# Four-layer graph network with layer norms, pipelined over pairs of graphs

A Trainium2 kernel in raw Bass, and a series of changes to it. Each change is traced through the code, then its result is given.

The kernel runs steps `t` from 0 to `PAIRS + LAYERS - 2`, and in step `t` layer `l` works on pair `t - l`, a pair being `P` rows that hold two graphs. The sync engine loads inputs and stores outputs, the tensor engine does matmuls and transposes into PSUM banks, and the scalar and vector engines split results into a high and a low `F32R` part, so that each product is three matmul passes. The Pool engine adds some biases and computes `rstd` from `var_eps`. Each engine runs its own `body`, and semaphores alone order them: `st.now(l)` is layer `l`'s count including this step, and `st.before(l)` is the count without it. Buffers such as `x1`, `x2`, `x3` and `x0_in` exist once, so each rewrite has to wait for the last reader.

## The inputs

The reference program's inputs, by name, type and shape:

~~~text
x: float32 [128, 64, 512]
adj: float32 [128, 64, 64]
L0_gnn_Wv: float32 [512, 512]
L0_gnn_bv: float32 [512]
L0_gnn_aw: float32 [1024, 1]
L0_gnn_ab: float32 [1]
L0_gnn_Wk: float32 [3, 512, 512]
L0_gnn_bk: float32 [3, 512]
L1_gnn_W1: float32 [512, 512]
L1_gnn_b1: float32 [512]
L1_gnn_W2: float32 [512, 512]
L1_gnn_b2: float32 [512]
L1_gnn_W3: float32 [512, 512]
L1_gnn_b3: float32 [512]
L2_gnn_Wq_w: float32 [512, 512]
L2_gnn_Wq_b: float32 [512]
L2_gnn_Wk_w: float32 [512, 512]
L2_gnn_Wk_b: float32 [512]
L2_gnn_Wv_w: float32 [512, 512]
L2_gnn_Wv_b: float32 [512]
L3_gnn_W_qk: float32 [128, 512]
L3_gnn_W_v: float32 [512, 512]
~~~

## The kernel

This version passes the check below. Parts that the changes do not touch are left out, as marked.

~~~python
from contextlib import ExitStack
import concourse.bass as bass
from concourse import mybir
F32 = mybir.dt.float32
F32R = mybir.dt.float32r
ALU = mybir.AluOpType
ACT = mybir.ActivationFunctionType
AX = mybir.AxisListType
H, L = 0, 1
PASSES = ((H, H), (H, L), (L, H))
P = 128
LAYERS = 4
LN_EPS = 1e-5
ROWSUM_EPS = 1e-12
SLOPE = 0.2
def wait(eng, sem, count):
    if isinstance(count, int) and count <= 0:
        return
    eng.wait_ge(sem, count)
def build(nc, x, adj, Wv0, bv0, aw0, ab0, Wk0, bk0, W1, b1, W2, b2, W3, b3,
          Wq2, bq2, Wk2, bk2, Wv2, bv2, Wqk3, Wv3, out):
    graphs, N, D = x.shape
    C = D // P
    PAIRS = graphs * N // P
    E3 = Wqk3.shape[0] // 2
    SCALE3 = float(E3) ** -0.5
    HALVES = (slice(0, N), slice(N, P))
# ... lines 28 to 32 left out
    with ExitStack() as ctx:
        def sb(name, shape, dt=F32):
            return ctx.enter_context(nc.sbuf_tensor(name, shape, dt))
        def sem(name):
            return ctx.enter_context(nc.semaphore(name))
        EDGE = ROW = 2
# ... lines 39 to 47 left out
        with ExitStack() as early:
            aw_all, bv_all, *bias_hops = (early.enter_context(nc.sbuf_tensor(n, [P, w, D], F32)) for n, w in
# ... lines 50 to 58 left out
        def col(n=1):
            used_cols[0] += n
            return cols[:, used_cols[0] - n:used_cols[0]]
# ... lines 62 to 67 left out
        SLOTS = 5
        with ExitStack() as staging:
            def stage(name, shape, dt=F32):
                return staging.enter_context(nc.sbuf_tensor(name, shape, dt))
# ... lines 72 to 92 left out
        adj_blocks = sb("adj_blocks", [P, 2, P])
        adjT = sb("adjT", [P, 2, 2, P], F32R)
        x2 = sb("x2", [P, D])
        x2T = sb("x2T", [P, 2, C, P], F32R)
        value2 = sb("value2", [P, 2, D], F32R)
        adj2 = sb("adj2", [P, N])
        attn2 = sb("attn2", [P, N])
        probs2 = sb("probs2", [P, P])
        probs2T = sb("probs2T", [P, 2, P], F32R)
        x3 = sb("x3", [P, D])
        x3T = sb("x3T", [P, 2, C, P], F32R)
        query2T = x3T
        q3 = sb("q3", [P, E3])
        k3 = sb("k3", [P, 2, E3], F32R)
        sum_of = [x0_res, x1, x2, x3]
        norm_of = [x0_res, x2, x3, x0_in]
        edge_i = col()
        rowsum0, inv0 = col(), col()
        rowbias2 = col()
        rowsum2, inv2 = col(), col()
        w3, max3, exp3, sum3, inv3, gate3 = col(), col(), col(), col(), col(), col()
        stats = [col(6) for _ in range(LAYERS)]
        moments = [col(2) for _ in range(LAYERS)]
        var_eps = [col() for _ in range(LAYERS)]
        rstd = [col() for _ in range(LAYERS)]
        shift = {l: col() for l in (0, 3)}
        SETUP_GROUPS = C + 3 + 2 * C + 1
        BANK = 512
        bank = [ctx.enter_context(nc.psum_tensor(f"bank{i}", [P, BANK], F32)) for i in range(4)]
        pair_a = ctx.enter_context(nc.psum_tensor("pair_a", [P, 2 * BANK], F32))
        pair_b = ctx.enter_context(nc.psum_tensor("pair_b", [P, 2 * BANK], F32))
        hop1_ps, mid_ps, turn_ps, gcn_ps = (b[:] for b in bank)
        banks = [b[:] for b in bank] + [pair_a[:, 0:BANK], pair_a[:, BANK:], pair_b[:, 0:BANK], pair_b[:, BANK:]]
        LEAD_A, LEAD_B = D // 2, (D + 2 * E3) // 2
# ... lines 127 to 138 left out
        VECTORS = 6
        s_bias_loaded = sem("bias_loaded")
        BIASES = 7
# ... lines 142 to 144 left out
        PLAIN_SLOT = ((3, 16), (4, 16), (2, 32), (3, 32), (4, 32), (2, 48))
        ON_POOL = 2
# ... lines 147 to 173 left out
        class Step:
            def __init__(self, t):
                self.t = t
            def on(self, layer):
                return not isinstance(self.t, int) or 0 <= self.t - layer < PAIRS
            def now(self, layer):
                n = self.t - layer + 1
                return max(0, min(n, PAIRS)) if isinstance(n, int) else n
            def before(self, layer):
                n = self.t - layer
                return max(0, min(n, PAIRS)) if isinstance(n, int) else n
            def pair_follows(self):
                return not isinstance(self.t, int) or self.t < PAIRS - 1
            def blocks_follow(self):
                return not isinstance(self.t, int) or self.t < PAIRS + LAYERS - 2
        def run_steps(eng, body):
            for t in range(LAYERS):
                body(Step(t))
            with eng.Fori(LAYERS, PAIRS - 1) as t:
                body(Step(t))
            for t in range(PAIRS - 1, PAIRS + LAYERS - 1):
                body(Step(t))
        block = ctx.enter_context(nc.Block())
        @block.sync
        def _(sp):
# ... lines 199 to 202 left out
            def load(i):
                w, slot, free, count = matrices[i]
                if free is not None:
                    sp.wait_ge(free, count)
                dst = raw[slot][:, 0, :] if w.shape[0] == P else raw[slot][:]
                src = w if w.shape[0] == P else w.rearrange("(c p) n -> p c n", p=P)
                sp.dma_start(dst, src).then_inc(s_slot[slot], 16)
# ... lines 210 to 215 left out
            def row(v):
                return v.rearrange("(a n) -> a n", a=1)
# ... lines 218 to 224 left out
            for dst, b in ((bias_hop[:], bk0[0]), (bias_hops[0][:, 0, :], bk0[1]), (bias_hops[1][:, 0, :], bk0[2]), (bias_gcn1[:], b1),
                           (bias_gcn2[:], b2), (bias_gcn3[:], b3), (bias_v2[:], bv2)):
                sp.dma_start(dst, row(b).broadcast_to([P, D])).then_inc(s_bias_loaded, 16)
            sp.dma_start(x0_in[:], x_pairs[0]).then_inc(s["x0_loaded"], 16)
            sp.dma_start(adj0[:], adj_pairs[0]).then_inc(s["adj0_loaded"], 16)
            for i in range(4, len(matrices)):
                load(i)
            sp.wait_ge(s_setup_dve, 1)
            sp.wait_ge(s_pool_lo, ON_POOL)
            sp.wait_ge(s_group, SETUP_GROUPS)
            sp.wait_ge(s_pool_const, 3)
            def body(st):
                t = st.t
                nxt = Step(t + 1)
                if st.blocks_follow():
                    wait(sp, s["adjT_mm"], t)
                    for slot, layer in ((0, 1), (1, 3)):
                        if nxt.on(layer):
                            for g in range(2):
                                sp.dma_start(adj_blocks[HALVES[g], slot, HALVES[g]],
                                             adj_graphs[t + 1 - layer, g]).then_inc(s["blocks_loaded"], 16)
                if st.pair_follows():
                    wait(sp, s["x0T_mm"], st.now(0))
                    wait(sp, s["out_stored"], 16 * st.before(3))
                    sp.dma_start(x0_in[:], x_pairs[t + 1]).then_inc(s["x0_loaded"], 16)
                    wait(sp, s["alpha0"], st.now(0))
                    sp.dma_start(adj0[:], adj_pairs[t + 1]).then_inc(s["adj0_loaded"], 16)
                if nxt.on(2):
                    wait(sp, s["attn2"], st.now(2))
                    sp.dma_start(adj2[:], adj_pairs[t - 1]).then_inc(s["adj2_loaded"], 16)
                if st.on(0):
                    wait(sp, s["turn1_mm"], 3 * st.now(1))
                    wait(sp, s["x1_bias"], st.now(1))
                    wait(sp, s["queryT_mm"], st.now(2))
                    sp.dma_start(x0_res[:], x_pairs[t]).then_inc(s["res_loaded"], 16)
                if st.on(3):
                    sp.wait_ge(s_x[3], st.now(3))
                    sp.dma_start(out_pairs[t - 3], norm_of[3][:]).then_inc(s["out_stored"], 16)
            run_steps(sp, body)
            sp.wait_ge(s["out_stored"], 16 * PAIRS)
        @block.gpsimd
        def _(pool):
            nc.gpsimd.memset(ident[:], 0.0).then_inc(s_pool_const, 1)
            pool.wait_ge(s_pool_const, 1)
            nc.gpsimd.affine_select(out=ident[:], in_=ident[:], compare_op=ALU.not_equal, fill=1.0,
                                    base=0, pattern=[[-1, P]], channel_multiplier=1).then_inc(s_pool_const, 1)
            nc.gpsimd.memset(minus_half, -0.5)
            for i in range(len(plain) - ON_POOL, len(plain)):
                w = plain[i]
                pool.wait_ge(s_plain_hi, i + 1)
                nc.gpsimd.tensor_tensor(w[:, L, :, 0:D], raw[PLAIN_SLOT[i][0]][:], w[:, H, :, 0:D].bitcast(F32),
                                        ALU.subtract).then_inc(s_pool_lo, 1)
            pool.wait_ge(s_setup_dve, 1)
            pool.wait_ge(s_pool_lo, ON_POOL)
            pool.wait_ge(s_group, SETUP_GROUPS)
            nc.gpsimd.memset(trans0[:], 0.0)
            nc.gpsimd.memset(probs2[:], 0.0)
            nc.gpsimd.memset(adj_blocks[:], 0.0).then_inc(s_pool_const, 1)
            pool.wait_ge(s_bias_loaded, 16 * BIASES)
            def inv_std(layer, count):
                pool.wait_ge(s_vareps[layer], count)
                nc.gpsimd.tensor_tensor(rstd[layer], var_eps[layer], minus_half, ALU.pow).then_inc(s_rstd[layer], 1)
            def body(st):
                n0, n1, n2, n3 = (st.now(l) for l in range(LAYERS))
                if st.on(1):
                    pool.wait_ge(s_x[0], n1)
                    wait(pool, s_x[1], st.before(1))
                    nc.gpsimd.tensor_tensor(x1[:], x0_res[:], bias_gcn3[:], ALU.add).then_inc(s["x1_bias"], 1)
                if st.on(2):
                    pool.wait_ge(s["x2T_mm"], n2)
                    nc.gpsimd.tensor_tensor(x2[:], x2[:], bias_v2[:], ALU.add).then_inc(s["x2_bias"], 1)
                for layer, count in ((3, n3), (2, n2), (0, n0), (1, n1)):
                    if st.on(layer):
                        inv_std(layer, count)
            run_steps(pool, body)
        def blocks_wait(eng, st):
            if isinstance(st.t, int):
                loads = 2 * (min(st.t + 1, PAIRS) + max(0, min(st.t - 1, PAIRS)))
            else:
                loads = 2 * (2 * st.t)
            eng.wait_ge(s["blocks_loaded"], 16 * loads)
        @block.tensor
        def _(pe):
            mm = nc.tensor.matmul
            group = [0]
            def begin():
                if group[0] >= 8:
                    pe.wait_ge(s_group_out, group[0] - 7)
                if group[0] == 7:
                    pe.wait_ge(s_edge_used, 1)
                group[0] += 1
                return banks[(group[0] - 1) % 8]
# ... lines 317 to 356 left out
            def turn(dst, src):
                for c in range(C):
                    last = nc.tensor.transpose(dst[:, c * P:(c + 1) * P], src[:, c * P:(c + 1) * P], ident[:])
                return last
            def rows_times(dst, xT, w, chunks=range(C), stop=True):
                for c in chunks:
                    for i, (a, b) in enumerate(PASSES):
                        last = mm(dst, xT[:, a, c, :], w[:, b, c, :], start=c == 0 and i == 0,
                                  stop=stop and c == C - 1 and i == 2)
                return last
            def rows_times_wide(dst, xT, w, lead, stop=True):
                for c in range(C):
                    for i, (a, b) in enumerate(PASSES):
                        for part in (slice(0, lead), slice(lead, dst.shape[1])):
                            last = mm(dst[:, part], xT[:, a, c, :], w[:, b, c, part], start=c == 0 and i == 0,
                                      stop=stop and c == C - 1 and i == 2)
                return last
            def mix(dst, mT, y, start=True, stop=True):
                for i, (a, b) in enumerate(PASSES):
                    last = mm(dst, mT[a], y[:, b], start=start and i == 0, stop=stop and i == 2)
                return last
            def high_low(t):
                return [t[:, H], t[:, L]]
            def support(count, w):
                pe.wait_ge(s["feat_hi"], count)
                pe.wait_ge(s["feat_lo"], count)
                rows_times(gcn_ps, feat1, w).then_inc(s["support_mm"], 1)
            def aggregate(count):
                pe.wait_ge(s["node_hi"], count)
                pe.wait_ge(s["node_lo"], count)
                mix(gcn_ps, [adjT[:, a, 0, :] for a in (H, L)], node1).then_inc(s["gcn_mm"], 1)
            def turn_hidden(count):
                pe.wait_ge(s["hidden1"], count)
                turn(gcn_ps, hidden1).then_inc(s["turn1_mm"], 1)
            def turn_x0(count):
                pe.wait_ge(s["x0_loaded"], 16 * count)
                turn(turn_ps, x0_in).then_inc(s["x0T_mm"], 1)
            def begin_hop1(count):
                pe.wait_ge(s["x0T_hi"], count)
                pe.wait_ge(s["x0T_lo"], count)
                rows_times(hop1_ps, x0T, w_hop1, chunks=range(C - 1), stop=False)
            def body(st):
# ... lines 399 to 403 left out
                if three:
                    pe.wait_ge(s_x[2], n3)
                    wait(pe, s["x0T_lo"], n0)
                    turn(turn_ps, x3).then_inc(s["x3T_mm"], 1)
                if one:
                    pe.wait_ge(s_x[0], n1)
                    wait(pe, s_sum[1], p1)
                    turn(gcn_ps, x0_res).then_inc(s["turn1_mm"], 1)
                if zero:
                    wait(pe, s["adjT_lo"], st.t)
                    wait(pe, s["exp2"], p2)
                    rows_times_wide(wide_a, x0T, w_hop2, LEAD_A).then_inc(s["hop2_mm"], 1)
                if two:
                    pe.wait_ge(s_x[1], n2)
                    wait(pe, s_sum[0], p0)
                    turn(mid_ps, x2).then_inc(s["x2T_mm"], 1)
                if one:
                    support(3 * p1 + 1, w_gcn1)
# ... lines 422 to 426 left out
                if three:
                    pe.wait_ge(s["x3T_hi"], n3)
                    pe.wait_ge(s["x3T_lo"], n3)
                    wait(pe, s_sum[2], p2)
                    rows_times_wide(wide_b, x3T, w_v3, LEAD_B).then_inc(s["value3_mm"], 1)
                if one:
                    aggregate(3 * p1 + 1)
# ... lines 434 to 441 left out
                if three:
# ... lines 443 to 445 left out
                    mm(nbr3_ps, adjT[:, H, 1, :], k3[:], start=True, stop=False)
                    mm(nbr3_ps[:, 0, :], adjT[:, L, 1, :], k3[:, H], start=False, stop=True).then_inc(s["nbr3_mm"], 1)
                if zero:
                    pe.wait_ge(s["trans0"], n0)
                    wait(pe, s["x3T_lo"], n3)
                    nc.tensor.transpose(turn_ps[:, 0:P], trans0[:], ident[:]).then_inc(s["trans0T_mm"], 1)
                if two:
                    rows_times(mid_ps, x2T, w_v2).then_inc(s["value_mm"], 1)
                if three:
                    pe.wait_ge(s["diag3"], n3)
# ... lines 456 to 462 left out
                if zero:
                    pe.wait_ge(s["trans0T_hi"], n0)
                    pe.wait_ge(s["trans0T_lo"], n0)
                    pe.wait_ge(s["y2_hi"], n0)
                    mix(hop1_ps, high_low(trans0T), hop_y, start=False).then_inc(s["hop12_mm"], 1)
                if zero:
                    wait(pe, s_sum[0], p0)
                    wait(pe, s["value_hi"], n2)
                    wait(pe, s["value_lo"], n2)
                    rows_times(mid_ps, x0T, w_hop0, chunks=range(1), stop=False)
                if one:
                    aggregate(3 * p1 + 2)
                if two:
                    pe.wait_ge(s["queryT_hi"], n2)
                    pe.wait_ge(s["queryT_lo"], n2)
                    for c in range(C):
                        mm(scores_ps, query2T[:, H, c, :], x2T[:, :, c, :], start=c == 0, stop=False)
                        last = mm(scores_ps[:, 0, :], query2T[:, L, c, :], x2T[:, H, c, :], start=False, stop=c == C - 1)
                    last.then_inc(s["scores_mm"], 1)
                if zero:
                    rows_times(mid_ps, x0T, w_hop0, chunks=range(1, 2), stop=False)
                if one:
                    turn_hidden(2 * p1 + 2)
                if zero:
                    rows_times(mid_ps, x0T, w_hop0, chunks=range(2, C), stop=False).then_inc(s["hop0_mm"], 1)
                if two:
                    pe.wait_ge(s["probs2"], n2)
                    wait(pe, s["trans0T_lo"], n0)
                    wait(pe, s["x3T_lo"], n3)
                    nc.tensor.transpose(turn_ps[:, 0:P], probs2[:], ident[:]).then_inc(s["probs2T_mm"], 1)
                if zero:
                    pe.wait_ge(s["y1_hi"], n0)
                    pe.wait_ge(s["y1_lo"], n0)
                    mix(mid_ps, high_low(trans0T), hop_y, start=False).then_inc(s["hop_mm"], 1)
                if st.blocks_follow():
                    blocks_wait(pe, st)
                    wait(pe, s["queryT_lo"], n2)
                    wait(pe, s["y2_lo"], n0)
                    wait(pe, s["adjT_lo"], st.t)
                    for slot in range(2):
# ... lines 503 to 509 left out
                if two:
                    pe.wait_ge(s["probs2T_hi"], n2)
                    pe.wait_ge(s["probs2T_lo"], n2)
                    pe.wait_ge(s["value_lo"], n2)
                    wait(pe, s_sum[3], n3)
                    wait(pe, s_sum[2], p2)
                    mix(mix_ps, high_low(probs2T), value2).then_inc(s["mix_mm"], 1)
                if one:
# ... lines 518 to 526 left out
        def _(act):
            def copy(dst, src):
                return nc.scalar.activation(dst, src, ACT.Copy)
# ... lines 530 to 547 left out
            act.wait_ge(s_pool_lo, ON_POOL)
            def chunks(ps):
                return ps.rearrange("p (c n) -> p c n", c=C)
            def high(dst, src, ready, ready_count, done):
                act.wait_ge(ready, ready_count)
                copy(dst, src).then_inc(done, 1)
            def turn_x0(count):
                act.wait_ge(s["x0T_mm"], count)
                wait(act, s["hop0_mm"], count - 1)
                copy(x0T[:, H], chunks(turn_ps)).then_inc(s["x0T_hi"], 1)
            def feat_high(count, function=ACT.Relu):
                wait(act, s["support_mm"], count - 1)
                act.wait_ge(s["turn1_mm"], count)
                nc.scalar.activation(feat1[:, H], chunks(gcn_ps), function).then_inc(s["feat_hi"], 1)
            def normalise(l, count):
                act.wait_ge(s_shift[l], count)
                nc.scalar.activation(norm_of[l][:], sum_of[l][:], ACT.Identity, bias=shift[l], scale=rstd[l]) \
                    .then_inc(s_x[l], 1)
            def node_high(count):
                wait(act, s["gcn_mm"], count - 1)
                high(node1[:, H], gcn_ps, s["support_mm"], count, s["node_hi"])
            def body(st):
# ... lines 570 to 588 left out
                if three:
                    wait(act, s["w3"], p3)
                    act.wait_ge(s["value3_mm"], n3)
                    copy(q3[:], wide_b[:, D:D + E3]).then_inc(s["q3"], 1)
                    wait(act, s["nbr3_mm"], p3)
                    copy(k3[:, H], wide_b[:, D + E3:]).then_inc(s["k3_hi"], 1)
                if one:
                    feat_high(3 * p1 + 2)
# ... lines 597 to 607 left out
                if one:
                    node_high(3 * p1 + 2)
                if two:
                    wait(act, s["value3_mm"], n3)
                    high(query2T[:, H], chunks(queryT_ps), s["queryT_mm"], n2, s["queryT_hi"])
                if zero:
                    high(hop_y[:, H], hop1_ps, s["hop12_mm"], n0, s["y1_hi"])
                if two:
                    act.wait_ge(s["scores2"], n2)
                    nc.scalar.activation(attn2[:], attn2[:], ACT.Exp, bias=rowbias2).then_inc(s["exp2"], 1)
                if one:
                    feat_high(3 * p1 + 3)
                if two:
                    wait(act, s["mix_mm"], p2)
                    high(probs2T[:, H], turn_ps[:, 0:P], s["probs2T_mm"], n2, s["probs2T_hi"])
                if st.pair_follows():
                    turn_x0(st.t + 2)
                if one:
                    node_high(3 * p1 + 3)
                if three:
                    if st.pair_follows():
                        act.wait_ge(s["x0T_mm"], st.t + 2)
                    wait(act, s["out_stored"], 16 * p3)
                    normalise(3, n3)
                if zero:
                    normalise(0, n0)
                if st.blocks_follow():
                    wait(act, s["gcn_mm"], 3 * n1)
                    wait(act, s["nbr3_mm"], n3)
                    act.wait_ge(s["adjT_mm"], st.t + 1)
                    copy(adjT[:, H], adjT_ps.rearrange("p (a n) -> p a n", a=2)).then_inc(s["adjT_hi"], 1)
            turn_x0(1)
            run_steps(act, body)
        @block.vector
        def _(dve):
            setup_step = [0]
            def link(ins):
                setup_step[0] += 1
                ins.then_inc(s_dve_setup, 1)
                dve.wait_ge(s_dve_setup, setup_step[0])
# ... lines 648 to 657 left out
            link(ve.tensor_tensor_reduce(out=junk[:, 0:C], in0=bq_col[:], in1=bk_col[:], scale=1.0, scalar=0.0,
                                         op0=ALU.mult, op1=ALU.add, accum_out=sums[:, 0:1]))
            ve.tensor_tensor(node_ident[:], ident[:, 0:N], ident[:, N:P], ALU.add).then_inc(s_small_ready, 1)
            for a in range(2):
                last = ve.tensor_tensor_reduce(out=junk, in0=bv_all[:, 0, :], in1=aw_all[:, a, :], scale=1.0, scalar=0.0,
# ... lines 663 to 714 left out
            dve.wait_ge(s_pool_lo, ON_POOL)
            def chunks(ps):
                return ps.rearrange("p (c n) -> p c n", c=C)
            def low(dst, src, high, hi_done, hi_count, done):
                dve.wait_ge(hi_done, hi_count)
                ve.tensor_tensor(dst, src, high.bitcast(F32), ALU.subtract).then_inc(done, 1)
            def feat_low(count):
                dve.wait_ge(s["feat_hi"], count)
                ve.scalar_tensor_tensor(out=feat1[:, L], in0=chunks(gcn_ps), scalar=0.0, in1=feat1[:, H].bitcast(F32),
                                        op0=ALU.max, op1=ALU.subtract).then_inc(s["feat_lo"], 1)
            def hidden(gcn_count, bias, query_count):
                dve.wait_ge(s["gcn_mm"], gcn_count)
                wait(dve, s["turn1_mm"], gcn_count)
                wait(dve, s["queryT_mm"], query_count)
                ve.tensor_tensor(hidden1[:], gcn_ps, bias[:], ALU.add).then_inc(s["hidden1"], 1)
            def node_low(count):
                low(node1[:, L], gcn_ps, node1[:, H], s["node_hi"], count, s["node_lo"])
            def diagonal_blocks(dst, src, scale, done):
                for g in HALVES:
                    last = ve.tensor_scalar(dst[g, g], src[g, :], scale[g, :], None, ALU.mult)
                last.then_inc(done, 1)
            def statistics(l, count):
                dve.wait_ge(s_sum[l], count)
                ve.bn_stats(stats[l], sum_of[l][:]).then_inc(s_stats[l], 1)
            def moments_of(l):
                ve.bn_aggr(moments[l], stats[l]).then_inc(s_moments[l], 1)
            def add_eps(l, count):
                dve.wait_ge(s_moments[l], count)
                ve.tensor_scalar(var_eps[l], moments[l][:, 1:2], LN_EPS, None, ALU.add).then_inc(s_vareps[l], 1)
            def normalise(l, count):
                dve.wait_ge(s_rstd[l], count)
                ve.tensor_scalar(norm_of[l][:], sum_of[l][:], moments[l][:, 0:1], rstd[l], ALU.subtract, ALU.mult) \
                    .then_inc(s_x[l], 1)
            def shift_of(l, count):
                dve.wait_ge(s_rstd[l], count)
                ve.scalar_tensor_tensor(out=shift[l], in0=moments[l][:, 0:1], scalar=-1.0, in1=rstd[l],
                                        op0=ALU.mult, op1=ALU.mult).then_inc(s_shift[l], 1)
            def turn_x0(count):
                wait(dve, s["hop0_mm"], count - 1)
                low(x0T[:, L], chunks(turn_ps), x0T[:, H], s["x0T_hi"], count, s["x0T_lo"])
            def body(st):
# ... lines 756 to 762 left out
                if zero:
                    low(hop_y[:, L], wide_a[:, 0:D], hop_y[:, H], s["y2_hi"], n0, s["y2_lo"])
                    wait(dve, s["edge_bc_mm"], p0)
                    wait(dve, s["w3_bc_mm"], p3)
                    ve.tensor_scalar(diag0[:], node_ident[:], wide_a[:, D:D + 1], None, ALU.mult) \
                        .then_inc(s["diag0"], 1)
                    ve.tensor_tensor(edge_i, wide_a[:, D + 1:D + 2], edge_const, ALU.add).then_inc(s["edge_i"], 1)
                if two:
                    low(x2T[:, L], chunks(mid_ps), x2T[:, H], s["x2T_hi"], n2, s["x2T_lo"])
                if one:
                    node_low(3 * p1 + 1)
                if zero:
                    dve.wait_ge(s["edge_bc_mm"], n0)
                    dve.wait_ge(s["edge_i"], n0)
                    wait(dve, s["exp3_all"], p3)
                    ve.tensor_scalar(edge0[:], edge_bc_ps, edge_i, None, ALU.add).then_inc(s["edge_sum"], 1)
                    dve.wait_ge(s["edge_sum"], n0)
                    ve.scalar_tensor_tensor(out=edge0[:], in0=edge0[:], scalar=SLOPE, in1=edge0[:], op0=ALU.mult,
# ... lines 781 to 783 left out
                    ve.tensor_tensor_reduce(out=edge0[:], in0=edge0[:], in1=adj0[:], scale=1.0, scalar=0.0,
                                            op0=ALU.mult, op1=ALU.add, accum_out=rowsum0).then_inc(s["alpha0"], 1)
                    dve.wait_ge(s["alpha0"], n0)
                    ve.tensor_scalar(rowsum0, rowsum0, ROWSUM_EPS, None, ALU.add).then_inc(s["den0"], 1)
                    dve.wait_ge(s["den0"], n0)
                    ve.reciprocal(inv0, rowsum0).then_inc(s["inv0"], 1)
# ... lines 790 to 797 left out
                if two:
                    dve.wait_ge(s["query_mm"], n2)
                    wait(dve, s["exp2"], p2)
                    ve.tensor_tensor(rowbias2, wide_a[:, D:D + 1], row_const, ALU.add).then_inc(s["rowbias2"], 1)
                if one:
                    feat_low(3 * p1 + 2)
                if three:
                    dve.wait_ge(s["nbr3_mm"], n3)
                    dve.wait_ge(s["q3"], n3)
                    wait(dve, s["trans0"], n0)
                    wait(dve, s["exp3_all"], p3)
                    wait(dve, s["exp3"], p3)
                    wait(dve, s["w3_bc_mm"], p3)
                    wait(dve, s["edge_bc_mm"], n0)
                    q_twice = q3[:].rearrange("p (a n) -> p a n", a=1).broadcast_to([P, 2, E3])
                    ve.tensor_tensor_reduce(out=work3[:], in0=q_twice, in1=nbr3_ps, scale=SCALE3, scalar=0.0,
                                            op0=ALU.mult, op1=ALU.add, accum_out=w3).then_inc(s["w3"], 1)
                    dve.wait_ge(s["w3"], n3)
                    ve.tensor_scalar(diag3[:], node_ident[:], w3, None, ALU.mult).then_inc(s["diag3"], 1)
                if zero:
                    low(trans0T[:, L], turn_ps[:, 0:P], trans0T[:, H], s["trans0T_hi"], n0, s["trans0T_lo"])
                if two:
                    wait(dve, s["turn1_mm"], 3 * p1 + 2 if one else 3 * n1)
                    ve.tensor_tensor(query2[:], wide_a[:, 0:D], bias_key2[:], ALU.add).then_inc(s["query2"], 1)
                if two:
                    low(value2[:, L], mid_ps, value2[:, H], s["value_hi"], n2, s["value_lo"])
                if three:
                    dve.wait_ge(s["w3_bc_mm"], n3)
                    ve.reduce_max(max3, w3_bc_ps, AX.X).then_inc(s["max3"], 1)
                    dve.wait_ge(s["max3"], n3)
                    ve.tensor_scalar(max3, max3, -1.0, None, ALU.mult).then_inc(s["neg3"], 1)
                if one:
                    node_low(3 * p1 + 2)
                if two:
                    low(query2T[:, L], chunks(queryT_ps), query2T[:, H], s["queryT_hi"], n2, s["queryT_lo"])
                if one:
                    hidden(3 * p1 + 2, bias_gcn2, n2)
                if two:
                    dve.wait_ge(s["scores_mm"], n2)
                    wait(dve, s["probs2"], p2)
                    for g in HALVES:
                        last = ve.tensor_reduce(attn2[g, :], scores_ps[g, :, g].rearrange("p a n -> p n a"), AX.X, ALU.add)
                    last.then_inc(s["scores2"], 1)
                if zero:
                    low(hop_y[:, L], hop1_ps, hop_y[:, H], s["y1_hi"], n0, s["y1_lo"])
                if three:
                    dve.wait_ge(s["exp3_all"], n3)
                    ve.reciprocal(inv3, sum3).then_inc(s["inv3"], 1)
                    dve.wait_ge(s["inv3"], n3)
                    dve.wait_ge(s["exp3"], n3)
                    ve.tensor_tensor(gate3, exp3, inv3, ALU.mult).then_inc(s["gate3"], 1)
                if two:
                    dve.wait_ge(s["exp2"], n2)
                    dve.wait_ge(s["adj2_loaded"], 16 * n2)
                    ve.tensor_tensor_reduce(out=attn2[:], in0=attn2[:], in1=adj2[:], scale=1.0, scalar=0.0,
                                            op0=ALU.mult, op1=ALU.add, accum_out=rowsum2).then_inc(s["attn2"], 1)
                    dve.wait_ge(s["attn2"], n2)
                    ve.reciprocal(inv2, rowsum2).then_inc(s["inv2"], 1)
                    dve.wait_ge(s["inv2"], n2)
                    wait(dve, s["probs2T_mm"], p2)
                    diagonal_blocks(probs2, attn2, inv2, s["probs2"])
                if three:
                    dve.wait_ge(s["gate3"], n3)
                    dve.wait_ge(s["value3_mm"], n3)
                    ve.scalar_tensor_tensor(out=x3[:], in0=wide_b[:, 0:D], scalar=gate3, in1=x3[:], op0=ALU.mult,
                                            op1=ALU.add).then_inc(s_sum[3], 1)
                if two:
                    low(probs2T[:, L], turn_ps[:, 0:P], probs2T[:, H], s["probs2T_hi"], n2, s["probs2T_lo"])
                if three:
                    statistics(3, n3)
                if one:
                    feat_low(3 * p1 + 3)
                if three:
                    dve.wait_ge(s_stats[3], n3)
                    ve.memset(pad, 0.0)
                    moments_of(3)
# ... lines 874 to 876 left out
                if zero:
                    dve.wait_ge(s["hop_mm"], n0)
                    ve.tensor_tensor(mid_ps, mid_ps, bias_hop[:], ALU.add).then_inc(s["hop_bias"], 1)
                if two:
                    dve.wait_ge(s["mix_mm"], n2)
                    dve.wait_ge(s["x2_bias"], n2)
                    ve.tensor_tensor(x2[:], mix_ps, x2[:], ALU.add).then_inc(s_sum[2], 1)
                if zero:
                    dve.wait_ge(s["hop_bias"], n0)
                    dve.wait_ge(s["res_loaded"], 16 * n0)
                    ve.scalar_tensor_tensor(out=x0_res[:], in0=mid_ps, scalar=0.0, in1=x0_res[:], op0=ALU.max,
                                            op1=ALU.add).then_inc(s_sum[0], 1)
                if three:
                    shift_of(3, n3)
                if two:
                    statistics(2, n2)
                if zero:
                    statistics(0, n0)
                if one:
                    node_low(3 * p1 + 3)
                if two:
                    dve.wait_ge(s_stats[2], n2)
                if zero:
                    dve.wait_ge(s_stats[0], n0)
                if zero or two:
                    ve.memset(pad, 0.0)
                if two:
                    moments_of(2)
                if zero:
                    moments_of(0)
                if two:
                    add_eps(2, n2)
                if zero:
                    add_eps(0, n0)
                if two:
                    wait(dve, s_x[3], n3)
                    normalise(2, n2)
                if zero:
                    shift_of(0, n0)
                if one:
                    dve.wait_ge(s["gcn_mm"], 3 * n1)
                    dve.wait_ge(s["x1_bias"], n1)
                    ve.tensor_tensor(x1[:], gcn_ps, x1[:], ALU.add).then_inc(s_sum[1], 1)
                if st.blocks_follow():
                    low(adjT[:, L], adjT_ps.rearrange("p (a n) -> p a n", a=2), adjT[:, H],
                        s["adjT_hi"], st.t + 1, s["adjT_lo"])
                if one:
                    statistics(1, n1)
                    dve.wait_ge(s_stats[1], n1)
                    ve.memset(pad, 0.0)
                    moments_of(1)
                    add_eps(1, n1)
                    wait(dve, s_x[2], n2)
                    normalise(1, n1)
            turn_x0(1)
            run_steps(dve, body)
_INS = ['x', 'adj', 'L0_gnn_Wv', 'L0_gnn_bv', 'L0_gnn_aw', 'L0_gnn_ab', 'L0_gnn_Wk', 'L0_gnn_bk',
        'L1_gnn_W1', 'L1_gnn_b1', 'L1_gnn_W2', 'L1_gnn_b2', 'L1_gnn_W3', 'L1_gnn_b3',
        'L2_gnn_Wq_w', 'L2_gnn_Wq_b', 'L2_gnn_Wk_w', 'L2_gnn_Wk_b', 'L2_gnn_Wv_w', 'L2_gnn_Wv_b',
        'L3_gnn_W_qk', 'L3_gnn_W_v']
def kernel(**inputs):
    import numpy as _np
    import concourse.bacc as _bacc
    from concourse import mybir as _mybir
    from concourse.bass_utils import run_bass_kernel_spmd as _run
    nc = _bacc.Bacc("TRN2", target_bir_lowering=False, num_devices=1)
    arrays, args = {}, []
    for name in _INS:
        a = _np.ascontiguousarray(inputs[name])
        arrays[f"in_{name}_dram"] = a
        args.append(nc.dram_tensor(f"in_{name}_dram", a.shape, _mybir.dt.from_np(a.dtype), kind="ExternalInput").ap())
    args.append(nc.dram_tensor("out_0_dram", inputs["x"].shape, _mybir.dt.float32, kind="ExternalOutput").ap())
# ... lines 949 to 952 left out
~~~

## The check

Each version is built for the chip and then run in the instruction-level simulator with its race detector on. The run must end, and the outputs must be finite and agree with the reference within bounds. A version can fail by a data race (a PSUM bank conflict among them), a semaphore race, a deadlock, NaN or inf, wrong values, a read of memory that it has not written, or a refusal by the build. The simulator fills memory that was never written with NaN and refuses most reads of bytes that still belong to an earlier tile.

## Change 1, to the kernel above

~~~diff
--- before.py
+++ after.py
@@ -846,11 +846,25 @@
                     dve.wait_ge(s["inv3"], n3)
                     dve.wait_ge(s["exp3"], n3)
                     ve.tensor_tensor(gate3, exp3, inv3, ALU.mult).then_inc(s["gate3"], 1)
+                if three:
+                    dve.wait_ge(s["gate3"], n3)
+                    dve.wait_ge(s["value3_mm"], n3)
+                    ve.scalar_tensor_tensor(out=x3[:], in0=wide_b[:, 0:D], scalar=gate3, in1=x3[:], op0=ALU.mult,
+                                            op1=ALU.add).then_inc(s_sum[3], 1)
+                    statistics(3, n3)
                 if two:
                     dve.wait_ge(s["exp2"], n2)
                     dve.wait_ge(s["adj2_loaded"], 16 * n2)
+                    if three:
+                        dve.wait_ge(s_stats[3], n3)
                     ve.tensor_tensor_reduce(out=attn2[:], in0=attn2[:], in1=adj2[:], scale=1.0, scalar=0.0,
                                             op0=ALU.mult, op1=ALU.add, accum_out=rowsum2).then_inc(s["attn2"], 1)
+                if three:
+                    if not two:
+                        dve.wait_ge(s_stats[3], n3)
+                    moments_of(3)
+                    add_eps(3, n3)
+                if two:
                     dve.wait_ge(s["attn2"], n2)
                     ve.reciprocal(inv2, rowsum2).then_inc(s["inv2"], 1)
                     dve.wait_ge(s["inv2"], n2)
~~~

The change inserts, around the `attn2` reduction on the vector engine, a block that adds the gated value to `x3`, takes its statistics and calls `moments_of(3)` and `add_eps(3, n3)`; it deletes no line. Two things are to be checked: whether `bn_aggr` reads `stats[3]` only after `bn_stats` has finished, and whether `x3` takes the gated value and `s_sum[3]` rises exactly once per pair.

The inserted `statistics(3, n3)` issues `bn_stats` with `then_inc(s_stats[3], 1)`. With `two`, `dve.wait_ge(s_stats[3], n3)` stands before the `attn2` reduction; without it, the `if not two:` branch waits before `moments_of(3)`. In step 3 `n3` is 1 and that `bn_stats` takes the count from 0 to 1, so the inserted `bn_aggr` reads finished statistics.

The older `if three:` block after `diagonal_blocks` is still there. It issues the same `scalar_tensor_tensor` onto `x3`, again with `then_inc(s_sum[3], 1)`. So `x3` takes the gated value twice and `s_sum[3]` rises by two per pair.

In step 3 the first add brings `s_sum[3]` to 1. The second add then writes `x3`, and the older `statistics(3, n3)` waits for `s_sum[3] >= 1`, which the first add already met. The `low` between them waits only on `probs2T_hi`. The Trainium skill's page "VectorE: DVE Perf Modes" says the DRAIN after each op does not make a read after a write on this engine safe, and here no wait or explicit drain covers the second add, so `bn_stats` reads `x3` in a race with the second add. The doubled term is a second fault, met only when outputs are compared.

Verdict: it fails with a data race.

Result: the version failed with a data race.

~~~text
RaceCondition: Single-core race (core 0)
READ(x3) without proper synchronization with prior op WRITE(x3) which is DVE instruction #220, but this READ is only synchronized with DVE instructions through #219.
Prior Instruction I-2995 : DVE TensorScalarPtr wait:S[value3_mm]>=1 out=[dt.float32@x3_set:[[512, 128], [1, 512]]] in=[dt.float32@pair_b_set+192:[[1024, 128], [1, 512]], dt.float32@cols_set+15:[[96, 128], [1, 1]], dt.float32@x3_set:[[512, 128], [1, 512]]] op0=AluOpType.mult reverse0=False op1=AluOpType.add reverse1=False apply_transpose=False is_tensor_scalar_addr=False is_scalar_tensor_tensor=True is_tensor_tensor_scan=False negate_second_output=False  update:S[sum3]++1
[cut]
~~~

## Change 2, to the kernel above

~~~diff
--- before.py
+++ after.py
@@ -479,12 +479,10 @@
                         mm(scores_ps, query2T[:, H, c, :], x2T[:, :, c, :], start=c == 0, stop=False)
                         last = mm(scores_ps[:, 0, :], query2T[:, L, c, :], x2T[:, H, c, :], start=False, stop=c == C - 1)
                     last.then_inc(s["scores_mm"], 1)
-                if zero:
-                    rows_times(mid_ps, x0T, w_hop0, chunks=range(1, 2), stop=False)
                 if one:
                     turn_hidden(2 * p1 + 2)
                 if zero:
-                    rows_times(mid_ps, x0T, w_hop0, chunks=range(2, C), stop=False).then_inc(s["hop0_mm"], 1)
+                    rows_times(mid_ps, x0T, w_hop0, chunks=range(1, C), stop=False).then_inc(s["hop0_mm"], 1)
                 if two:
                     pe.wait_ge(s["probs2"], n2)
                     wait(pe, s["trans0T_lo"], n0)
~~~

The change drops the separate matmuls of chunk 1 of `w_hop0` before `turn_hidden` and issues chunks 1 to `C - 1` together after it. Two things are to be checked: whether `mid_ps` still accumulates every chunk once, with no other start in its bank before `hop_mm`, and whether nothing that `turn_hidden` waits for depends on a matmul now issued after it.

`rows_times` passes `start` only for `c == 0 and i == 0`. The `chunks=range(1)` call keeps its place and opens the sum; the merged call issues chunks 1 to `C - 1` with neither start nor stop; `mix(mid_ps, high_low(trans0T), hop_y, start=False)` closes it. Every chunk is added once, in the old order. Chunk 1 crosses only `turn_hidden`, whose transposes write `gcn_ps`, which is `bank[3]`, while `mid_ps` is `bank[1]`. The next transpose goes to `turn_ps`, `bank[2]`. The Trainium skill's page "PSUM — Partial Sum Buffer" limits a start's clearing to its own 2 KiB bank, so the sum in `mid_ps` is kept.

`turn_hidden` waits for `hidden1`, which the vector engine raises after `gcn_mm`, `turn1_mm` and `queryT_mm`. The deleted call carried no `then_inc`, so no engine could wait for chunk 1 by itself. `hop0_mm` rose after `turn_hidden` before and still does, once per pair, on the last matmul of chunk `C - 1`. Both `turn_x0` functions that rewrite `x0T` wait on `hop0_mm`, and matmuls complete in program order, so chunk 1's operand survives until it is used.

Verdict: it passes the check.

Result: the version passed the check.

## Change 3, to the kernel above

~~~diff
--- before.py
+++ after.py
@@ -627,7 +627,6 @@
                 if three:
                     if st.pair_follows():
                         act.wait_ge(s["x0T_mm"], st.t + 2)
-                    wait(act, s["out_stored"], 16 * p3)
                     normalise(3, n3)
                 if zero:
                     normalise(0, n0)
~~~

The change removes the scalar engine's wait on `out_stored` before `normalise(3, n3)`, which writes `x0_in`. Two things are to be checked: whether the `x0T_mm` wait, where `st.pair_follows()` holds, places `normalise` behind the previous store of `x0_in`, and whether that store has also finished before `normalise` writes in the steps where `st.pair_follows()` is false.

Where `st.pair_follows()` holds, the sync engine first does `wait(sp, s["out_stored"], 16 * st.before(3))`, which counts every store of earlier steps, and then loads `x0_in`, bringing `x0_loaded` to `16 * (t + 2)`. The tensor engine's `turn_x0` waits for that count and raises `x0T_mm` to `t + 2`, the value the scalar engine waits for. In these steps the previous store has ended before `normalise(3, n3)`.

The other steps are `PAIRS - 1` to `PAIRS + 2`. In the first three, a load of `x0_res` or `adj_blocks` is queued behind the store and waited for ahead of `shift_of(3, n3)`. The Trainium skill's page "DMA: Bandwidth & Descriptors" lets a later descriptor's completion in one queue of one engine prove that an earlier one there has finished reading, and by its rule transfers of 128 or 64 rows use all 16 engines.

In step `PAIRS + 2`, `blocks_follow`, `pair_follows`, `nxt.on(2)` and `st.on(0)` are all false, so the sync engine queues no load behind the store of pair `PAIRS - 2`. The wait left in `normalise`, on `s_shift[3]`, follows the statistics of `x3`. The scalar engine therefore writes `x0_in` while that store may still be reading it: a data race.

Verdict: it fails with a data race.

Result: the version failed with a data race.

~~~text
RaceCondition: Single-core race (core 0)
WRITE(x0_in) without proper synchronization with prior op READ(x0_in) that updates out_stored to 1008, but this WRITE only waited on out_stored >= 992. The prior op is SDMA packets on HWDGE queue of SP (qSPDynamicHW) engines 0,1,2,3,4,5,6,7,8,9,10,11,12,13,14,15 (#599 on engine 0).
Prior Instruction I-237 :  SP DMACopy wait:S[x4]>=63 out=[dt.float32@out_0_dram_set+4063232:[[512, 128], [1, 512]]] in=[dt.float32@x0_in_set:[[512, 128], [1, 512]]] queue=qSPDynamicHW mode=Copy oob_is_err=True cce_op=AluOpType.bypass single_packet=False ant_dge_precooked=True  update:S[out_stored]+=16
[cut]
~~~

## Change 4, to the kernel above

~~~diff
--- before.py
+++ after.py
@@ -105,7 +105,7 @@
         q3 = sb("q3", [P, E3])
         k3 = sb("k3", [P, 2, E3], F32R)
         sum_of = [x0_res, x1, x2, x3]
-        norm_of = [x0_res, x2, x3, x0_in]
+        norm_of = [x0_res, x2, x3, x3]
         edge_i = col()
         rowsum0, inv0 = col(), col()
         rowbias2 = col()
@@ -245,7 +245,6 @@
                                              adj_graphs[t + 1 - layer, g]).then_inc(s["blocks_loaded"], 16)
                 if st.pair_follows():
                     wait(sp, s["x0T_mm"], st.now(0))
-                    wait(sp, s["out_stored"], 16 * st.before(3))
                     sp.dma_start(x0_in[:], x_pairs[t + 1]).then_inc(s["x0_loaded"], 16)
                     wait(sp, s["alpha0"], st.now(0))
                     sp.dma_start(adj0[:], adj_pairs[t + 1]).then_inc(s["adj0_loaded"], 16)
@@ -259,7 +258,7 @@
                     sp.dma_start(x0_res[:], x_pairs[t]).then_inc(s["res_loaded"], 16)
                 if st.on(3):
                     sp.wait_ge(s_x[3], st.now(3))
-                    sp.dma_start(out_pairs[t - 3], norm_of[3][:]).then_inc(s["out_stored"], 16)
+                    sp.dma_start(out_pairs[t - 3], x3[:]).then_inc(s["out_stored"], 16)
             run_steps(sp, body)
             sp.wait_ge(s["out_stored"], 16 * PAIRS)
         @block.gpsimd
@@ -622,13 +621,10 @@
                     high(probs2T[:, H], turn_ps[:, 0:P], s["probs2T_mm"], n2, s["probs2T_hi"])
                 if st.pair_follows():
                     turn_x0(st.t + 2)
+                if three:
+                    normalise(3, n3)
                 if one:
                     node_high(3 * p1 + 3)
-                if three:
-                    if st.pair_follows():
-                        act.wait_ge(s["x0T_mm"], st.t + 2)
-                    wait(act, s["out_stored"], 16 * p3)
-                    normalise(3, n3)
                 if zero:
                     normalise(0, n0)
                 if st.blocks_follow():
@@ -892,8 +888,6 @@
                     statistics(2, n2)
                 if zero:
                     statistics(0, n0)
-                if one:
-                    node_low(3 * p1 + 3)
                 if two:
                     dve.wait_ge(s_stats[2], n2)
                 if zero:
@@ -908,8 +902,10 @@
                     add_eps(2, n2)
                 if zero:
                     add_eps(0, n0)
-                if two:
-                    wait(dve, s_x[3], n3)
+                if one:
+                    node_low(3 * p1 + 3)
+                if two:
+                    wait(dve, s["out_stored"], 16 * n3)
                     normalise(2, n2)
                 if zero:
                     shift_of(0, n0)
~~~

The change normalises layer 3 in place in `x3`, stores from there instead of `x0_in`, and moves `normalise(3, n3)` earlier and `node_low` later. Two things are to be checked: whether every read of `x3`, the store included, ends before `normalise(2, n2)` overwrites it, and whether the new order and the `out_stored` wait leave no circular wait among the engines.

In step `t`, `x3` is read by the transpose `turn(turn_ps, x3)`, the `gate3` add, `bn_stats`, the in-place `normalise(3, n3)` and the store. Matmuls complete in program order, so `value3_mm`, which the add awaits, covers the transpose. The add raises `s_sum[3]`, the statistics lead through `s_rstd[3]` to `s_shift[3]`, the scalar engine raises `s_x[3]`, and the sync engine then stores. `n3` stores add exactly `16 * n3`, so the wait before `normalise(2, n2)` passes only when every one has ended. In step 2 `n3` is 0 and `x3` has no earlier reader.

For the circle, `shift_of(3, n3)` stands above both `node_low(3 * p1 + 3)` and the `out_stored` wait. The `hop_mm` and `mix_mm` it follows use `y1_hi` and `probs2T_hi`, raised before `normalise(3, n3)`. That shift releases `normalise(3, n3)`, after which `node_high` releases `node_low`. The store's earlier waits are already met: `adjT_mm` reached `t` in step `t - 1`, `alpha0` and `attn2` were raised above, and where `st.on(0)` holds the vector engine has already awaited `res_loaded`. Only `s_x[3]` remains, so every edge runs forward.

Verdict: it passes the check.

Result: the version passed the check.

## Change 5, to the kernel above

~~~diff
--- before.py
+++ after.py
@@ -259,7 +259,7 @@
                     sp.dma_start(x0_res[:], x_pairs[t]).then_inc(s["res_loaded"], 16)
                 if st.on(3):
                     sp.wait_ge(s_x[3], st.now(3))
-                    sp.dma_start(out_pairs[t - 3], norm_of[3][:]).then_inc(s["out_stored"], 16)
+                    sp.dma_start(out_pairs[t - 3], x3[:]).then_inc(s["out_stored"], 16)
             run_steps(sp, body)
             sp.wait_ge(s["out_stored"], 16 * PAIRS)
         @block.gpsimd
@@ -288,7 +288,7 @@
                 n0, n1, n2, n3 = (st.now(l) for l in range(LAYERS))
                 if st.on(1):
                     pool.wait_ge(s_x[0], n1)
-                    wait(pool, s_x[1], st.before(1))
+                    wait(pool, s_sum[1], st.before(1))
                     nc.gpsimd.tensor_tensor(x1[:], x0_res[:], bias_gcn3[:], ALU.add).then_inc(s["x1_bias"], 1)
                 if st.on(2):
                     pool.wait_ge(s["x2T_mm"], n2)
~~~

The change makes the output store read `x3` instead of `norm_of[3]`, and makes the Pool engine wait on `s_sum[1]` instead of `s_x[1]` before it rewrites `x1`. Two things are to be checked: whether the previous pair's reads of `x1` by `statistics` and `normalise` have all ended before that write, and whether `x3` holds layer 3's normalised result throughout the store.

`statistics(1, n1)` and `normalise(1, n1)` both read `x1`, after the add that raises `s_sum[1]`. In step 1 the Pool engine ends with `inv_std(1, 1)`, which waits for `s_vareps[1]`; that count follows `bn_stats` through the `s_stats[1]` and `s_moments[1]` waits. The statistics' read has therefore ended when the Pool engine enters step 2.

`normalise(1, 1)` is different: it waits for `s_rstd[1]`, which that same `inv_std` raises, and only then reads `x1` into `x2`. In step 2 the Pool engine waits for `s_x[0]` at 2, raised by layer 0's normalisation, and for `s_sum[1]` at 1, which the step 1 add already gave. Neither follows `normalise(1, 1)`; `s_x[1]` did. So `x0_res` plus `bias_gcn3` may be written to `x1` before the vector engine has read the old sum: a data race.

The store is a second fault. `norm_of[3]` is `x0_in`, so `x3` holds the sum before normalisation, and `normalise(2, n2)` rewrites it once `s_x[3]` rises, without awaiting the store. Layer 3 first runs in step 3, so the race on `x1` in step 2 is met first.

Verdict: it fails with a data race.

Result: the version failed with a data race.

~~~text
RaceCondition: Single-core race (core 0)
READ(x1) without proper synchronization with prior op WRITE(x1) which is Pool instruction #18, but this READ is only synchronized with Pool instructions through #17.
Prior Instruction I-270 :  PL TensorTensor wait:S[sum1]>=1 out=[dt.float32@x1_set:[[512, 128], [1, 512]]] in=[dt.float32@x0_res_set:[[512, 128], [1, 512]], dt.float32@bias_gcn3_set:[[512, 128], [1, 512]]] op=AluOpType.add  update:S[x1_bias]++1
[cut]
~~~
